# A change to a kernel

A Trainium2 kernel in raw Bass. Each change is traced through the code before it is run; then its result is given, and at the end why.

## The inputs

From the reference program:

~~~python
kernel_name = 'mk_seq_postln_d2_jaxref_r8_98fd07'
~~~

The reference program's inputs, by name, type and shape:

~~~text
L0_attn_hidden_states: float32 [1, 1024, 512]
L0_attn_w_q_down: float32 [512, 192]
L0_attn_w_q_up_nope: float32 [192, 4096]
L0_attn_w_q_up_rope: float32 [192, 2048]
L0_attn_w_kv_down: float32 [512, 64]
L0_attn_w_k_rope: float32 [512, 64]
L0_attn_w_uk: float32 [4096, 64]
L0_attn_w_uv: float32 [4096, 64]
L0_attn_w_out: float32 [4096, 512]
L0_ffn_W: float32 [512, 512]
L0_ffn_b: float32 [512]
L0_ffn_A: float32 [64, 512]
L0_ffn_B: float32 [512, 64]
L0_ffn_gate_w: float32 [4, 512]
L0_ffn_gate_b: float32 [4]
L1_attn_w_qkv: float32 [1536, 512]
L1_attn_q_ln_w: float32 [512]
L1_attn_q_ln_b: float32 [512]
L1_attn_k_ln_w: float32 [512]
L1_attn_k_ln_b: float32 [512]
L1_attn_w_out: float32 [512, 512]
L1_ffn_ln_w: float32 [512]
L1_ffn_gate_w: float32 [1792, 512]
L1_ffn_up_w: float32 [1792, 512]
L1_ffn_down_w: float32 [512, 1792]
~~~

## The kernel

This version passes the check below. Parts that the changes do not touch are left out, as marked.

~~~python
from contextlib import ExitStack
import numpy as np
import concourse.bass as bass
from concourse import mybir
F32 = mybir.dt.float32
F32R = mybir.dt.float32r
BF16 = mybir.dt.bfloat16
ACT = mybir.ActivationFunctionType
ALU = mybir.AluOpType
AX = mybir.AxisListType
P = 128
S = 1024
D = 512
ST = S // P
DK = D // P
BANK = 512
NEG = -3.0e38
H0, QL, KVL, DN, DR, DV = 32, 192, 64, 128, 64, 128
PAIRS = H0 // 2
SCALE0 = float(1.0 / np.sqrt(np.float32(DN + DR)))
SWAPS = ((slice(64, 96), slice(96, 128)), (slice(96, 128), slice(64, 96)))
def rope_tables():
    freqs = np.float32(1.0) / np.float32(10000.0) ** (np.arange(0, DR, 2, dtype=np.float32) / np.float32(DR))
    wavelengths = np.float32(2.0 * np.pi) / freqs
    ramp = np.clip((wavelengths / np.float32(4096.0) - np.float32(1.0)) / np.float32(31.0), 0, 1).astype(np.float32)
    inv = (freqs / (np.float32(1.0) - ramp + ramp * np.float32(40.0))).astype(np.float32)
    f = np.arange(S, dtype=np.float32)[None, :] * inv[:, None]
    cos, sin = np.cos(f).astype(np.float32), np.sin(f).astype(np.float32)
    return np.tile(cos, (4, 1)), np.concatenate([-sin, sin, -sin, sin])
class Alloc:
    def __init__(self, nc, ctx):
        self.nc, self.ctx = nc, ctx
    def sb(self, name, shape, dt=F32):
        return self.ctx.enter_context(self.nc.sbuf_tensor(name, shape, dt))
    def ps(self, name, shape, dt=F32):
        return self.ctx.enter_context(self.nc.psum_tensor(name, shape, dt))
    def sem(self, name):
        return self.ctx.enter_context(self.nc.semaphore(name))
def from_one(eng, sem, value):
    if not (isinstance(value, int) and value <= 0):
        eng.wait_ge(sem, value)
def three(pe, out, terms, start=True, stop=True):
    for n, (l, r) in enumerate(terms):
        last = pe.matmul(out, l, r, start=start and n == 0, stop=stop and n == len(terms) - 1)
    return last
class PairWeights:
    NWQ, NWO = 4, 2
    def __init__(self, al, io):
        self.io = io
        self.nope = al.sb("nope_t", [P, 2, QL])
        self.wuk, self.wuv = al.sb("wuk", [P, 2, KVL]), al.sb("wuv", [P, 2, KVL])
        self.wout = al.sb("wout", [P, 2, D])
        self.wa_f, self.wb_f = al.sb("wa_f", [P, 2 * P]), al.sb("wb_f", [QL - P, 2 * P])
        self.wq_in, self.wo_in = al.sem("b_wq_in"), al.sem("b_wo_in")
# ... lines 55 to 64 left out
def stage_latent(nc, io, keep):
    with ExitStack() as ctx:
        al = Alloc(nc, ctx)
# ... lines 68 to 76 left out
        pj = [al.ps(f"pj{i}", [P, BANK]) for i in range(3)]
        pc = al.ps("pc", [P, ST, KVL])
        x_in, wd_in = [keep.x_in, al.sem("a_x_in1")], al.sem("a_wd_in")
        const_ok, xT_ps, xTh_ok, xTl_ok = (al.sem(n) for n in ("a_const", "a_xT_ps", "a_xTh", "a_xTl"))
        wdh_ok, wdl_ok = al.sem("a_wdh"), al.sem("a_wdl")
        proj_ps, act_ev, dve_ev = al.sem("a_proj"), al.sem("a_act_ev"), al.sem("a_dve_ev")
        kf_ok, kh_ok = al.sem("a_kf"), al.sem("a_kh")
        ckv_ps, done = al.sem("a_ckv_ps"), al.sem("a_done")
        tiles = [(QL, P), (0, P), (P, QL - P)]
        with nc.Block() as block:
# ... lines 87 to 101 left out
            def _(pool):
                pool.memset(keep.ident[:], 0.0).then_inc(const_ok, 1)
                pool.memset(keep.ident_b[:], 0.0).then_inc(const_ok, 1)
                pool.memset(keep.mask[:], 0.0).then_inc(const_ok, 1)
                pool.memset(keep.mask_t[:], 0.0).then_inc(const_ok, 1)
                pool.wait_ge(const_ok, 4)
                for m in (keep.ident, keep.ident_b):
                    pool.affine_select(out=m[:], in_=m[:], compare_op=ALU.not_equal, fill=1.0, base=0,
                                       pattern=[[-1, P]], channel_multiplier=1).then_inc(const_ok, 1)
                pool.affine_select(out=keep.mask[:], in_=keep.mask[:], compare_op=ALU.is_ge, fill=NEG, base=0,
                                   pattern=[[-1, P]], channel_multiplier=1).then_inc(const_ok, 1)
                pool.affine_select(out=keep.mask_t[:], in_=keep.mask_t[:], compare_op=ALU.is_ge, fill=NEG, base=0,
                                   pattern=[[1, P]], channel_multiplier=-1).then_inc(const_ok, 1)
            @block.tensor
            def _(pe):
# ... lines 117 to 125 left out
                for n in range(2):
                    pe.wait_ge(xTl_ok, 4 * n + 4)
                    half = slice(n * BANK, (n + 1) * BANK)
                    for t, (c, m) in enumerate(tiles):
# ... lines 130 to 136 left out
                        three(pe, pj[t][0:m, :], terms).then_inc(proj_ps, 1)
# ... lines 138 to 142 left out
            def _(act):
# ... lines 144 to 146 left out
                for n in range(2):
                    half = slice(n * BANK, (n + 1) * BANK)
# ... lines 149 to 161 left out
            def _(dve):
# ... lines 163 to 170 left out
                rope = slice(64, 128)
                for n in range(2):
                    half = slice(n * BANK, (n + 1) * BANK)
                    dve.wait_ge(proj_ps, 3 * n + 1)
                    dve.tensor_tensor(k_f[rope, half], pj[0][rope, :], keep.cos[rope, half], ALU.mult).then_inc(dve_ev, 1)
                    for to, at in SWAPS:
                        dve.scalar_tensor_tensor(out=k_sw[to, half], in0=pj[0][at, :], scalar=-1.0, in1=keep.sin[at, half],
# ... lines 178 to 191 left out
def stage_mla(nc, io, keep):
    with ExitStack() as ctx:
        al = Alloc(nc, ctx)
# ... lines 195 to 203 left out
        probs = [al.sb(f"probs{i}", [P, S]) for i in range(4)]
        nmax, ssum = al.sb("nmax0", [P, 4]), al.sb("ssum", [P, 2 * ST])
        rinv, rT, rb = al.sb("rinv", [P, 2, ST]), al.sb("rT", [2, S]), al.sb("rb", [P, S])
        pt = [al.sb(f"pt{g}", [P, 2, 4 * (g + 1), BANK]) for g in range(2)]
# ... lines 208 to 210 left out
        sc = [al.ps(f"sc{i}", [P, S]) for i in range(2)]
        tb = [al.ps(f"tb{i}", [P, 4, P]) for i in range(2)]
        mb = [al.ps(f"mb{i}", [P, BANK]) for i in range(2)]
        names = ("scores negmax exp inv pt_ps pt_act pt_dve pv olat_h olat_l wlat_ps wlat_ev "
                 "wsplit qp qrot qadd turned qh ql wo_ps wo_h op").split()
        (scores, negmax, exped, inv, pt_ps, pt_act, pt_dve, pv, olat_h, olat_l, wlat_ps, wlat_ev,
         wsplit, qp, qrot, qadd, turned_ok, qh_ok, ql_ok, wo_ps, woh_ok, op) = (al.sem("b_" + n) for n in names)
        mb_read, rb_in, rope_sw = ([al.sem(f"b_{n}{i}") for i in range(2)] for n in ("mb_read", "rb_in", "rope_sw"))
# ... lines 219 to 228 left out
        WORK = {0: [("out", 0)], 1: [("out", 1), ("sums", 1)], 2: [("values", 1), ("latent", 0)],
                3: [("values", 2), ("out", 2)], 4: [("out", 3), ("values", 3)], 5: [("query", 0)], 6: [("query", 1)],
                7: [("out", 4), ("out", 5)], 8: [("query", 2)], 9: [("query", 3), ("sums", 0)], 10: [("out", 6), ("out", 7)],
                11: [("out_weights", 0)], 12: [("values", 0)]}
# ... lines 233 to 235 left out
        DVE_WORK = {0: [("invert", 1), ("out", 0)], 1: [("out", 1), ("sums", 1)], 3: [("out", 2)],
                    4: [("out", 3), ("values", 3)], 7: [("out", 4), ("out", 5)], 8: [("invert", 0)],
                    9: [("sums", 0)], 10: [("out", 6), ("out", 7)], 11: [("out_weights", 0)], 12: [("values", 0)]}
# ... lines 239 to 242 left out
        BANK_OF = {"sums": (0, 0), "latent": (0,), "out_weights": (1,), "out": OUT_BANK, "query": (0, 1, 0, 1),
                   "values": (0, 1, 1, 1)}
        def pair_of(kind, k):
            if kind in ("latent", "query", "split_query", "lower_weights", "rope", "load_q"):
                return 1
            late = kind == "out" or (kind == "values" and k > 0) or (kind in ("sums", "invert", "split_out", "lower_out") and k == 1)
# ... lines 249 to 253 left out
        def reads(rnd, kind, k):
            b = BANK_OF[kind][k]
            same = lambda r: [w for n in range(NS) for w in works(WORK, r, n)
                              if BANK_OF[w[0]][w[1]] == b and w not in (("values", 1), ("values", 2))]
            if not isinstance(rnd, int):
                return rnd * len(same(1)) + (reads(1, kind, k) - len(same(1)))
            return sum(len(same(r)) for r in range(-1, rnd)) + same(rnd).index((kind, k)) + 1
        def shape_of(rnd):
            return rnd if isinstance(rnd, int) else 1
        def rounds(eng, before, steps, after):
            before()
            steps(0, 0)
            with eng.Fori(0, (PAIRS - 2) // 2) as i:
                steps(i * 2 + 1, 1)
                steps(i * 2 + 2, 0)
            steps(PAIRS - 1, 1)
            after()
        def buffer_free(g):
            before = [m for m in range(g) if TB[m] == TB[g]]
            last, back = (before[-1], 0) if before else (max(m for m in range(NG) if TB[m] == TB[g]), 1)
            return ON_DVE[last], sum(ON_DVE[m] == ON_DVE[last] for m in range(last + 1)), back
        with nc.Block() as block:
            @block.sync
            def _(sp):
                def sums(rnd, p, g):
                    sp.wait_ge(mb_read[0], reads(rnd, "sums", g))
                    half = slice(g * BANK, (g + 1) * BANK)
                    for e in range(2):
                        sp.dma_start(rb[64 * e:64 * e + 64, half],
                                     rT[e:e + 1, half].unsqueeze(1).to_broadcast([1, 64, BANK])).then_inc(rb_in[g], 16)
# ... lines 284 to 294 left out
                def rope(rnd, r, k):
                    half = slice(k * BANK, (k + 1) * BANK)
# ... lines 297 to 317 left out
            def _(pe):
# ... lines 319 to 328 left out
                def query(rnd, r, k):
# ... lines 330 to 333 left out
                    cols, half = slice(t * P, (t + 1) * P), slice(h * BANK, (h + 1) * BANK)
                    three(pe, mb[k % 2][:], [
# ... lines 336 to 338 left out
                def score(p, n, u):
                    i, e = n // 2, n % 2
                    from_one(pe, exped, NS * p + n - 1)
                    if n < 2:
                        pe.wait_ge(qh_ok, 2 * p + e + 1)
                        pe.wait_ge(ql_ok, 2 * p + e + 1)
                    if n == 1 and isinstance(p, int) and p == 0:
                        pe.wait_ge(keep.x_in, K2)
                    k_h, k_l = ((keep.k_h, keep.k_l), (keep.k2_h, keep.k2_l))[e]
                    rows = slice(i * P, (i + 1) * P)
                    width = (i + 1) * P
                    for c0 in range(0, width, BANK):
                        w = min(BANK, width - c0)
                        keys = slice(c0, c0 + w)
                        diagonal = c0 + w == width
                        last = three(pe, sc[n % 2][:, keys], [
                            (q_h[u][e][:, rows], k_h[:, keys]), (q_h[u][e][:, rows], k_l[:, keys]),
                            (q_l[u][e][:, rows], k_h[:, keys])], stop=not diagonal)
                        if diagonal:
                            last = pe.matmul(sc[n % 2][:, width - P:width], keep.ident_b[:], keep.mask[:],
                                             start=False, stop=True)
                    last.then_inc(scores, 1)
                def turn(p, n):
                    pe.wait_ge(exped, NS * p + n + 1)
                    for g, (m, j0, nb) in enumerate(groups):
                        if m == n:
                            on_dve, count, back = buffer_free(g)
                            per_round = NDVE if on_dve else NACT
                            if not (back and isinstance(p, int) and p == 0):
                                pe.wait_ge(pt_dve if on_dve else pt_act, per_round * (p - back) + count)
                            for b in range(nb):
                                last = pe.transpose(tb[TB[g]][:, b, :], probs[n % 4][:, (j0 + b) * P:(j0 + b + 1) * P],
# ... lines 371 to 378 left out
                def values(rnd, p, k):
                    g = 0 if k == 0 else 1
                    blocks = (range(4), range(2), range(2, 4), range(4, 8))[k]
                    if k < 2:
                        pe.wait_ge(pt_act, NACT * p + (8 if g == 0 else NACT))
                        bank_free(rnd, "values", 0 if k == 0 else 3)
                    if k == 3:
                        pe.wait_ge(pt_dve, NDVE * p + NDVE)
                    for j in blocks:
                        off = max(0, j - 4 * g) * P
                        for e in range(2):
                            last = pe.matmul(mb[g][64 * e:64 * e + 64, off:BANK], keep.ckv[:, j, :],
                                             pt[g][:, e, j, off:BANK], start=(j == 0), stop=(j == 4 * g + 3))
                    if k in (0, 3):
                        last.then_inc(pv, 1)
# ... lines 394 to 399 left out
                def out(rnd, p, j):
# ... lines 401 to 405 left out
                    rows = slice(j * P, (j + 1) * P)
                    three(pe, mb[OUT_BANK[j]][:], [(ol_h[:, rows], wo_h[:]), (ol_h[:, rows], wo_l[:]),
                                             (ol_l[:, rows], wo_h[:])]).then_inc(op, 1)
                work = {"latent": latent, "query": query, "values": values, "sums": sums, "out_weights": out_weights, "out": out}
# ... lines 410 to 430 left out
            def _(act):
# ... lines 432 to 441 left out
                def query(rnd, r, k):
                    t, h = QUERIES[k]
                    half = slice(h * BANK, (h + 1) * BANK)
# ... lines 445 to 455 left out
                def split_out(rnd, p, g):
                    act.wait_ge(mb_read[g], reads(rnd, "values", 3 * g))
                    from_one(act, op, 8 * p - (0 if g else 4))
                    act.copy(ol_h[:, g * BANK:(g + 1) * BANK], ol_f[:, g * BANK:(g + 1) * BANK]).then_inc(olat_h, 1)
                def split_query(rnd, r, e, u):
                    act.wait_ge(mb_read[1], reads(rnd, "query", 3))
                    act.wait_ge(qadd, 4 * r + 4)
                    act.copy(q_h[1 - u][e][:], q_f[e][:]).then_inc(qh_ok, 1)
                def exp(p, n):
                    act.wait_ge(negmax, NS * p + n + 1)
                    if n in (0, 8):
                        from_one(act, inv, 2 * p - (1 if n == 0 else 0))
                    w, s = (n // 2 + 1) * P, n % 4
                    act.activation(probs[s][:, 0:w], sc[n % 2][:, 0:w], ACT.Exp, bias=nmax[:, s:s + 1],
                                   accum_out=ssum[:, n:n + 1]).then_inc(exped, 1)
                def turned(p, n):
                    i, e = n // 2, n % 2
                    for g, (m, j0, nb) in enumerate(groups):
                        if m == n and not ON_DVE[g]:
                            act.wait_ge(pt_ps, NG * p + g + 1)
                            act.copy(pt[i // 4][:, e, j0:j0 + nb, (i % 4) * P:(i % 4 + 1) * P],
                                     tb[TB[g]][:, 0:nb, :]).then_inc(pt_act, 1)
# ... lines 478 to 502 left out
            def _(dve):
                def invert(rnd, p, g):
                    dve.wait_ge(exped, NS * p + ST * (g + 1))
                    from_one(dve, turned_ok, 2 * p + g - 1)
                    dve.reciprocal(rinv[:, g, :], ssum[:, ST * g:ST * (g + 1)]).then_inc(inv, 1)
                def sums(rnd, p, g):
                    dve.wait_ge(turned_ok, 2 * p + g + 1)
                    from_one(dve, rb_in[g], 32 * p)
                    dve.tensor_copy(rT[:, g * BANK:(g + 1) * BANK], mb[0][0:2, :]).then_inc(mb_read[0], 1)
                def values(rnd, p, k):
                    g = 0 if k == 0 else 1
                    dve.wait_ge(pv, 2 * p + g + 1)
                    dve.wait_ge(rb_in[g], 32 * (p + 1))
                    from_one(dve, olat_l, 2 * p + g - 1)
                    half = slice(g * BANK, (g + 1) * BANK)
                    dve.tensor_tensor(ol_f[:, half], mb[g][:], rb[:, half], ALU.mult).then_inc(mb_read[g], 1)
                def out_weights(rnd, p, k):
                    dve.wait_ge(woh_ok, p + 1)
                    dve.tensor_tensor(wo_l[:], mb[1][:], wo_h[:].bitcast(F32), ALU.subtract).then_inc(mb_read[1], 1)
                def out(rnd, p, j):
                    dve.wait_ge(op, 8 * p + j + 1)
                    dve.tensor_tensor(keep.x[:, j, :], mb[OUT_BANK[j]][:], keep.x[:, j, :],
                                      ALU.add).then_inc(mb_read[OUT_BANK[j]], 1)
                def row_max(p, n):
                    dve.wait_ge(scores, NS * p + n + 1)
                    dve.tensor_reduce(nmax[:, n % 4:n % 4 + 1], sc[n % 2][:, 0:(n // 2 + 1) * P], AX.X, ALU.max,
                                      negate=True).then_inc(negmax, 1)
                def turned(p, n):
                    i, e = n // 2, n % 2
                    for g, (m, j0, nb) in enumerate(groups):
                        if m == n and ON_DVE[g]:
                            dve.wait_ge(pt_ps, NG * p + g + 1)
                            dve.tensor_copy(pt[i // 4][:, e, j0:j0 + nb, (i % 4) * P:(i % 4 + 1) * P],
                                            tb[TB[g]][:, 0:nb, :]).then_inc(pt_dve, 1)
                work = {"invert": invert, "sums": sums, "values": values, "out_weights": out_weights, "out": out}
# ... lines 538 to 558 left out
            def _(pool):
# ... lines 560 to 566 left out
                def lower_out(rnd, p, g):
                    half = slice(g * BANK, (g + 1) * BANK)
# ... lines 569 to 571 left out
                def rope(rnd, r, k):
                    half = slice(k * BANK, (k + 1) * BANK)
# ... lines 574 to 593 left out
class Norm:
    def __init__(self, al, name, n):
# ... lines 596 to 598 left out
        self.st_ok, self.root_ok, self.x_ok = (al.sem(f"{name}_{s}") for s in ("st", "root", "x"))
# ... lines 600 to 615 left out
RANKS = (8, 16, 32, 64)
MR = RANKS[-1]
NR = len(RANKS)
# ... lines 619 to 621 left out
def stage_route(nc, io, keep):
    with ExitStack() as ctx:
        al = Alloc(nc, ctx)
        w_f, ag_f, b_f = al.sb("c_w", [P, DK, D]), al.sb("c_ag", [MR + NR, D]), al.sb("c_b", [P, DK, MR])
        bias, gate_b = al.sb("c_bias", [P, D]), al.sb("c_gate_b", [P, NR])
# ... lines 627 to 639 left out
        w_in, b_in, tr_ps, tr_h, tr_l, ag_ps, ag_ev, route, biased, out_ps, out_ev = (
            al.sem("c_" + n) for n in names.split())
        jobs = [([w_f[:, t, k * P:(k + 1) * P] for k in range(DK)], (wT_h, wT_l), slice(t * P, (t + 1) * P)) for t in range(DK)]
        jobs += [([ag_f[:, k * P:(k + 1) * P] for k in range(DK)], (agT_h, agT_l), slice(0, MR + NR))]
        jobs += [([b_f[:, t, :] for t in range(DK)], (bT_h, bT_l), slice(0, P))]
        JX = len(jobs)
        jobs += [([keep.x[:, j, k * P:(k + 1) * P] for k in range(DK)], (xT_h, xT_l), slice(j * P, (j + 1) * P)) for j in range(ST)]
        JL = len(jobs)
        jobs += [([ag[:, 4 * n + t, 0:MR] for t in range(4)], (loT_h[:, 4 * n:4 * n + 4], loT_l[:, 4 * n:4 * n + 4]),
                  slice(0, P)) for n in range(2)]
# ... lines 650 to 652 left out
        with nc.Block() as block:
            @block.sync
            def _(sp):
# ... lines 656 to 659 left out
                sp.dma_start(bias[:], io["L0_ffn_b"].partition_broadcast(P)).then_inc(b_in, 16)
                sp.dma_start(gate_b[:], io["L0_ffn_gate_b"].partition_broadcast(P)).then_inc(b_in, 16)
                sp.dma_start(keep.wqkv, io["L1_attn_w_qkv"].rearrange("(t p) n -> p t n", p=P)).then_inc(keep.wqkv_in, 16)
                for n, name in enumerate(("q_ln_w", "q_ln_b", "k_ln_w", "k_ln_b")):
                    sp.dma_start(keep.qk_ln[:, n, :], io["L1_attn_" + name].partition_broadcast(P)).then_inc(keep.ln_in, 16)
            @block.tensor
            def _(pe):
# ... lines 667 to 679 left out
                for n in range(2):
# ... lines 681 to 686 left out
                    three(pe, po[n][0:MR + NR, :], terms).then_inc(ag_ps, 1)
# ... lines 688 to 719 left out
            def _(act):
                def split(n):
                    rows, cols = shape(n)
                    act.wait_ge(tr_ps, n + 1)
                    dst = jobs[n][1][0]
                    act.copy(dst[:, :, jobs[n][2]], tr[n % 2][0:cols, :, 0:rows]).then_inc(tr_h, 1)
# ... lines 726 to 730 left out
                for n in range(2):
                    act.wait_ge(ag_ps, n + 1)
                    act.copy(ag_t[:, n * BANK:(n + 1) * BANK], po[n][0:MR + NR, :]).then_inc(ag_ev, 1)
# ... lines 734 to 740 left out
            def _(dve):
                def split(n):
                    rows, cols = shape(n)
                    dst_h, dst_l = jobs[n][1]
                    dve.wait_ge(tr_h, n + 1)
                    dve.tensor_tensor(dst_l[:, :, jobs[n][2]], tr[n % 2][0:cols, :, 0:rows],
                                      dst_h[:, :, jobs[n][2]].bitcast(F32), ALU.subtract).then_inc(tr_l, 1)
# ... lines 748 to 757 left out
                split(JL - 1)
# ... lines 759 to 765 left out
                dve.tensor_reduce(top[:], scores, AX.X, ALU.max).then_inc(route, 1)
# ... lines 767 to 772 left out
                for r in range(1, NR):
                    c0, c1 = RANKS[r - 1], RANKS[r]
                    dve.tensor_tensor(ag[:, :, c0:c1], ag[:, :, c0:c1],
                                      less[:, :, r - 1:r].to_broadcast([P, ST, c1 - c0]), ALU.mult).then_inc(route, 1)
                for n in range(JL, JL + 2):
                    split(n)
# ... lines 779 to 789 left out
            def _(pool):
                pool.wait_ge(b_in, 32)
                for j in range(ST):
                    pool.wait_ge(tr_ps, JX + j + 1)
                    pool.tensor_tensor(keep.x[:, j, :], keep.x[:, j, :], bias[:], ALU.add).then_inc(biased, 1)
def stage_qkv(nc, io, keep):
    with ExitStack() as ctx:
        al = Alloc(nc, ctx)
# ... lines 798 to 805 left out
        tr_ps, tr_h, tr_l, out_ps, clip, scaled_q, scaled_k, done = (al.sem("d_" + n) for n in names.split())
        jobs = [([keep.x[:, j, k * P:(k + 1) * P] for k in range(DK)], xT_h, xT_l, slice(j * P, (j + 1) * P)) for j in range(ST)]
        jobs += [([keep.wqkv[:, t, k * P:(k + 1) * P] for k in range(DK)], wT_h, wT_l, slice(t * P, (t + 1) * P)) for t in range(NW)]
        order = [(j, c) for c in range(2) for j in range(ST)] + [(j, 2) for j in range(ST)]
        dest = (keep.q, keep.k, keep.v)
        with nc.Block() as block:
# ... lines 812 to 815 left out
            def _(pe):
                pe.wait_ge(keep.wqkv_in, 16)
                for n, (src, h, l, cols) in enumerate(jobs):
# ... lines 819 to 823 left out
                for n, (j, c) in enumerate(order):
# ... lines 825 to 828 left out
                    rows, cols = slice(j * P, (j + 1) * P), slice(c * D, (c + 1) * D)
# ... lines 830 to 833 left out
                    three(pe, po[n % 4][:], terms).then_inc(out_ps, 1)
            @block.scalar
            def _(act):
                for n, (src, h, l, cols) in enumerate(jobs):
# ... lines 838 to 841 left out
            def _(dve):
                for n, (src, h, l, cols) in enumerate(jobs):
                    dve.wait_ge(tr_h, n + 1)
                    dve.tensor_tensor(l[:, :, cols], tr[n % TURNS][:], h[:, :, cols].bitcast(F32), ALU.subtract).then_inc(tr_l, 1)
                for n, (j, c) in enumerate(order):
# ... lines 847 to 866 left out
            def _(pool):
                pool.dma_start(keep.masks[:], io["half_masks"]).then_inc(keep.masks_ok, 16)
# ... lines 869 to 875 left out
HG = 4
GROUPS = H1 // HG
EX = 16
KR = 64
BUFS = 3
def alibi_rows():
    m = np.arange(1, H1 + 1, dtype=np.float32) * np.float32(8.0 / H1)
    slope = np.float32(1.0) / np.power(np.float32(2.0), m)
    bits = slope.view(np.uint32)
    slope_h = ((bits + np.uint32(0x800)) & np.uint32(0xFFFFF000)).view(np.float32)
    slope_l = slope - slope_h
    q, k = (np.zeros((GROUPS, 2, EX, 2, S), np.float32) for _ in range(2))
    pos = np.arange(S, dtype=np.float32)
    sh, sl = (x.reshape(GROUPS, 2, 2).transpose(0, 2, 1)[..., None] for x in (slope_h, slope_l))
    k[:, :, 0] = k[:, :, 1] = 1.0
    q[:, :, 2], q[:, :, 3], q[:, :, 4], q[:, :, 5] = sh, sl, -pos, -pos
    k[:, :, 2], k[:, :, 3], k[:, :, 4], k[:, :, 5] = pos, pos, sh, sl
    return q, k
def half_masks():
    r, c = np.arange(P)[:, None] % KR, np.arange(P)[None, :]
    out = np.zeros((P, 6, P), np.float32)
    for b in range(2):
        row = r + KR * b
        out[:, b], out[:, 2 + b], out[:, 4 + b] = c == row, np.where(c > row, NEG, 0.0), np.where(row > c, NEG, 0.0)
    return out
CHUNKS = [(j, half) for half in range(2) for j in range(4 * (half + 1))]
NC = len(CHUNKS)
E_STEPS = HG * NC
M_UNITS = [(s, i, half) for i in reversed(range(ST)) for half in range(i // 4 + 1) for s in range(HG // 2)]
NM = len(M_UNITS)
AHEAD = 4
def chunk_cols(c):
    j, half = CHUNKS[c]
    first = max(j * P, half * BANK)
    return first, (half + 1) * BANK - first
def m_cols(n):
    s, i, half = M_UNITS[n]
    return half * BANK, min((i + 1) * P, (half + 1) * BANK) - half * BANK
def alibi_order():
# ... lines 915 to 918 left out
    for g in range(GROUPS):
        ahead = [("m", g + 1, n) for n in range(AHEAD, NM)] if g + 1 < GROUPS else []
        if g + 1 < GROUPS:
            ahead += [("top", g + 1, 0)]
        if g + 2 < GROUPS:
            ahead += [("m", g + 2, 0), ("rows", g + 1, 0)] + [("m", g + 2, n) for n in range(1, AHEAD)]
        elif g + 1 < GROUPS:
# ... lines 926 to 929 left out
        done, total = 0, sum(chunk_cols(c)[1] * HG for c in range(NC))
        at = 0
        for c in range(NC):
            for h in range(HG):
                order.append(("e", g, HG * c + h))
                done += chunk_cols(c)[1]
                while at < len(ahead) and at * total <= done * len(ahead):
                    order.append(ahead[at])
                    at += 1
# ... lines 939 to 944 left out
            elif g > 0:
                order.append(("pv", g - 1, NC - 1))
            if c == 2 and g > 0:
                order.append(("back", g - 1, 0))
        order += ahead[at:]
    return order + [("pv", GROUPS - 1, NC - 1), ("out", GROUPS - 1, 1), ("back", GROUPS - 1, 0)]
def stage_alibi(nc, io, keep):
    with ExitStack() as ctx:
        al = Alloc(nc, ctx)
        qT, kT = ([al.sb(f"{n}T{b}", [P, 2, S], F32R) for b in range(BUFS)] for n in "qk")
        alibi_in = [al.sem(f"e_alibi_in{b}") for b in range(BUFS)]
        ident2, mask_m, mask_e = keep.masks[:, 0:2, :], keep.masks[:, 2:4, :], keep.masks[:, 4:6, :]
        early = keep.gated_early[:].rearrange("p t c d -> p (t c d)")
        more = al.sb("stage", [P, 2, S])
        stages = [early[:, n * S:(n + 1) * S] for n in range(6)] + [more[:, n, :] for n in range(2)]
        vx = [al.sb(f"vx{u}", [P, ST, HG, 32]) for u in range(2)]
        RING, SLOTS = 3, 3
        probs = [al.sb(f"l1_probs{i}", [P, HG, BANK]) for i in range(RING)]
        pm = [al.sb(f"pm{u}", [P, HG, ST, 2]) for u in range(2)]
        nmax, nmax_h = al.sb("nmax", [P, HG, ST]), al.sb("nmax_h", [P, HG, ST], F32R)
        nmax_hl = al.sb("nmax_hl", [P, HG, 2, ST])
        mT = al.sb("mT", [HG * 2 * ST, P], F32R)
        oT = al.sb("oT", [P, S])
        rsum = al.sb("rsum", [P, ST, HG])
        sm = [al.ps(f"l1_sm{i}", [P, 2, BANK]) for i in range(2)]
        banks = al.ps("l1_banks", [P, SLOTS, BANK])
        pv = al.ps("l1_pv", [P, BANK])
        names = ("ones vx_ok turned high freed scores joined nmaxh split rows_ps rows_in sE exped pv_ps oT_ok "
                 "back recip")
        (ones, vx_ok, turned, high, freed, scores, joined, nmaxh_ok, split, rows_ps, rows_in, sE, exped, pv_ps,
         oT_ok, back_ps, recip) = (al.sem("e_" + n) for n in names.split())
        moved = [al.sem(f"e_moved{b}") for b in range(BUFS)]
        ROWS = 16 * 2 * HG
        MOVES = 16 * 6 * HG
        order = alibi_order()
        slot_kinds = ("build", "m", "rows", "back")
        uses = {item: n for n, item in enumerate(x for x in order if x[0] in slot_kinds)}
        def stage(chunk, which):
            return stages[4 * (chunk % 2) + which]
        def slot(item):
            return sm[uses[item] % 2]
        def cols(w, g, j=slice(None)):
            return w[:, j, g * (HG * HD1):(g + 1) * (HG * HD1)].rearrange("p j (h c) -> p j h c", h=HG)
        def half_rows(h):
            return slice(KR * (h % 2), KR * (h % 2) + KR)
        with nc.Block() as block:
            @block.sync
            def _(sp):
                def move(g):
                    chunk, b = g // 2, g % BUFS
                    sp.wait_ge(freed, uses["build", chunk, 1] + 1)
                    if g >= BUFS:
                        sp.wait_ge(sE, E_STEPS * (g - BUFS + 1))
                    for h in range(HG):
                        src = slice(KR * (g % 2) + HD1 * h, KR * (g % 2) + HD1 * (h + 1))
                        for dst, which in ((qT[b], (0, 0, 1)), (kT[b], (2, 3, 2))):
                            for n, w in enumerate(which):
# ... lines 1002 to 1004 left out
                def maxima(g):
                    sp.wait_ge(freed, uses["rows", g, 0] + 1)
                    for h in range(HG):
                        for c in range(2):
                            src = (2 * h + c) * ST
                            sp.dma_start(qT[g % BUFS][KR * (h % 2) + c:KR * (h % 2) + c + 1, h // 2, :].bitcast(F32),
# ... lines 1011 to 1014 left out
                for g in range(GROUPS):
                    if g >= 1 and g + 2 < GROUPS:
                        move(g + 2)
                    if g == GROUPS - 2:
                        sp.wait_ge(moved[(GROUPS - 2) % BUFS], MOVES * ((GROUPS - 2) // BUFS + 1))
                        sp.wait_ge(moved[(GROUPS - 1) % BUFS], MOVES * ((GROUPS - 1) // BUFS + 1))
                        prefetch_gated(sp, io, keep)
                    if g + 1 < GROUPS:
                        maxima(g + 1)
            @block.tensor
            def _(pe):
# ... lines 1026 to 1035 left out
                def m(g, n):
                    s, i, half = M_UNITS[n]
                    c0, w = m_cols(n)
                    b, diagonal = g % BUFS, c0 + w == (i + 1) * P
# ... lines 1040 to 1044 left out
                    for par in range(2):
                        r = half_rows(par)
                        last = pe.matmul(dst[:, par, 0:w], qT[b][r, s, i * P:(i + 1) * P], kT[b][r, s, c0:c0 + w],
                                         start=True, stop=not diagonal)
                    if diagonal:
                        for z in range(2):
                            for par in range(2):
                                r = half_rows(par)
                                last = pe.matmul(dst[:, par, w - P:w], ident2[r, z, :], mask_m[r, z, :], start=False, stop=z == 1)
                    last.then_inc(scores, 1)
                def rows(g):
                    slot_free(("rows", g, 0))
                    pe.wait_ge(split, g + 1)
                    pe.transpose(slot(("rows", g, 0))[0:HG * 2 * ST, 0, 0:P], nmax_hl[:].rearrange("p h c i -> p (h c i)"),
                                 keep.ident[:]).then_inc(rows_ps, 1)
                def e(g, n):
                    c, h = n // HG, n % HG
                    j, half = CHUNKS[c]
                    q0, w = chunk_cols(c)
                    b, r, at = g % BUFS, half_rows(h), (E_STEPS * g + n) % SLOTS
                    if n == 0:
                        pe.wait_ge(rows_in, ROWS * (g + 1))
                    from_one(pe, exped, E_STEPS * g + n + 1 - SLOTS)
                    diagonal = q0 == j * P
                    last = pe.matmul(banks[:, at, 0:w], kT[b][r, h // 2, j * P:(j + 1) * P], qT[b][r, h // 2, q0:q0 + w],
                                     start=True, stop=not diagonal)
                    if diagonal:
                        for z in range(2):
                            last = pe.matmul(banks[:, at, 0:P], ident2[r, z, :], mask_e[r, z, :], start=False, stop=z == 1)
                    last.then_inc(sE, 1)
                def values(g, c):
                    j, half = CHUNKS[c]
                    q0, w = chunk_cols(c)
                    pe.wait_ge(exped, E_STEPS * g + HG * (c + 1))
                    if c == 0:
                        pe.wait_ge(vx_ok, g + 1)
                    if j == 0:
                        from_one(pe, oT_ok, 2 * g + half)
                    for h in range(HG):
                        last = pe.matmul(pv[32 * h:32 * h + 32, q0 - half * BANK:q0 - half * BANK + w], vx[g % 2][:, j, h, :],
                                         probs[(NC * g + c) % RING][:, h, 0:w], start=(j == 0), stop=(j == 4 * half + 3))
                    last.then_inc(pv_ps, 1)
                def back(g):
                    slot_free(("back", g, 0))
                    pe.wait_ge(oT_ok, 2 * g + 2)
                    dst = slot(("back", g, 0))[:].rearrange("p b c -> p (b c)")
                    for j in range(ST):
                        last = pe.transpose(dst[:, j * P:(j + 1) * P], oT[:, j * P:(j + 1) * P], keep.ident[:])
                    last.then_inc(back_ps, 1)
                pe.wait_ge(keep.masks_ok, 16)
                for kind, g, n in order:
# ... lines 1096 to 1103 left out
                    elif kind == "pv":
                        values(g, n)
                    elif kind == "back":
                        back(g)
            @block.scalar
            def _(act):
# ... lines 1110 to 1117 left out
                def exp(g, n):
                    c, h = n // HG, n % HG
                    act.wait_ge(sE, E_STEPS * g + n + 1)
                    if h == 0:
                        from_one(act, pv_ps, NC * g + c - RING + 1)
                    w = chunk_cols(c)[1]
                    act.activation(probs[(NC * g + c) % RING][:, h, 0:w], banks[:, (E_STEPS * g + n) % SLOTS, 0:w],
                                   ACT.Exp).then_inc(exped, 1)
                def out(g, half):
                    act.wait_ge(pv_ps, NC * g + (NC if half else 4))
                    if half == 0:
                        from_one(act, back_ps, g)
                    act.copy(oT[:, half * BANK:(half + 1) * BANK], pv[:]).then_inc(oT_ok, 1)
# ... lines 1131 to 1138 left out
            def _(dve):
# ... lines 1140 to 1144 left out
                def m(g, n):
# ... lines 1146 to 1148 left out
                    dve.tensor_reduce(pm[g % 2][:, 2 * s:2 * s + 2, i, half], slot(("m", g, n))[:, :, 0:w], AX.X, ALU.max,
                                      negate=True).then_inc(freed, 1)
                def top(g):
# ... lines 1152 to 1155 left out
                    part = pm[g % 2]
                    dve.tensor_copy(nmax[:, :, 0:4], part[:, :, 0:4, 0]).then_inc(joined, 1)
                    dve.tensor_tensor(nmax[:, :, 4:8], part[:, :, 4:8, 0], part[:, :, 4:8, 1], ALU.min).then_inc(joined, 1)
                    dve.wait_ge(joined, 2 * g + 2)
                    dve.tensor_copy(nmax_h[:], nmax[:]).then_inc(nmaxh_ok, 1)
                    dve.wait_ge(nmaxh_ok, g + 1)
                    dve.tensor_copy(nmax_hl[:, :, 0, :], nmax_h[:].bitcast(F32))
                    dve.tensor_tensor(nmax_hl[:, :, 1, :], nmax[:], nmax_h[:].bitcast(F32), ALU.subtract).then_inc(split, 1)
                def rows(g):
                    from_one(dve, rows_in, ROWS * g)
                    dve.wait_ge(rows_ps, g + 1)
                    dve.tensor_copy(mT[:], slot(("rows", g, 0))[0:HG * 2 * ST, 0, 0:P]).then_inc(freed, 1)
                def back(g):
                    dve.wait_ge(back_ps, g + 1)
                    byhead = slot(("back", g, 0))[:].rearrange("p b c -> p (b c)").rearrange("p (j h c) -> p j h c", j=ST, h=HG)
                    if g > 0:
                        dve.wait_ge(freed, uses["back", g - 1, 0] + 1)
                    dve.reciprocal(rsum[:], byhead[:, :, :, HD1]).then_inc(recip, 1)
                    dve.wait_ge(recip, g + 1)
                    dve.tensor_tensor(cols(keep.attn, g), byhead[:, :, :, 0:HD1],
                                      rsum[:].unsqueeze(3).to_broadcast([P, ST, HG, HD1]), ALU.mult).then_inc(freed, 1)
                for kind, g, n in order:
# ... lines 1178 to 1185 left out
                    elif kind == "back":
                        back(g)
            @block.gpsimd
            def _(pool):
                def load_rows(g):
                    for dst, src in ((qT[g % BUFS], "alibi_q"), (kT[g % BUFS], "alibi_k")):
                        for par in range(2):
                            pool.dma_start(dst[KR * par:KR * par + EX, :, :], io[src][g, par]).then_inc(alibi_in[g % BUFS], 16)
                def values(g, u):
                    pool.tensor_copy(vx[u][:, :, :, 0:HD1], cols(keep.v, g)).then_inc(vx_ok, 1)
                for g in range(BUFS):
                    load_rows(g)
                for u in range(2):
                    pool.memset(vx[u][:], 0.0).then_inc(ones, 1)
                    pool.wait_ge(ones, 2 * u + 1)
                    pool.memset(vx[u][:, :, :, HD1:HD1 + 1], 1.0).then_inc(ones, 1)
                    pool.wait_ge(ones, 2 * u + 2)
                    values(u, u)
                for g in range(1, GROUPS - 1):
                    pool.wait_ge(sE, E_STEPS * g)
                    if g + 2 < GROUPS:
                        load_rows(g + 2)
                    pool.wait_ge(pv_ps, NC * g)
                    values(g + 1, (g + 1) % 2)
IM = 1792
IT = IM // P
EARLY = (0, 1, IT - 1)
def gated_weight(keep, t, c):
    return keep.gated_early[:, EARLY.index(t), c, :] if t in EARLY else keep.gated_late[:, t - 2, c, :]
def gated_load(t):
    return 0 if t in EARLY else min(t // 2, (IT - len(EARLY)) // 2)
def gated_landed(t):
    return 16 * sum(gated_load(x) == gated_load(t) for x in range(IT))
def load_gated(sp, io, keep, t):
    dst = keep.gated_early[:, EARLY.index(t)] if t in EARLY else keep.gated_late[:, t - 2]
# ... lines 1221 to 1225 left out
class Rows:
    def __init__(self, al, name, n, roots):
# ... lines 1228 to 1231 left out
        self.st_ok, self.var_ok, self.root_ok, self.inv_ok, self.x_ok = (
            al.sem(f"{name}_{s}") for s in ("st", "var", "root", "inv", "x"))
# ... lines 1234 to 1237 left out
    def apply(self, act, t, x):
        act.activation(x, x, ACT.Identity, bias=self.shift[:, t:t + 1], scale=self.inv[:, 0, t:t + 1]).then_inc(self.x_ok, 1)
EPS = 1e-5
def stage_gated(nc, io, keep, result):
    with ExitStack() as ctx:
        al = Alloc(nc, ctx)
# ... lines 1244 to 1247 left out
        keep.gated_late = al.sb("gated_late", [P, IT - len(EARLY), 3, D])
        lnw, spare = al.sb("lnw", [P, D]), al.sb("spare", [P, 1])
        wall_h, wall_l = al.sb("wall_h", [P, 6, D], F32R), al.sb("wall_l", [P, 6, D], F32R)
        ex, den, act_f = (al.sb(n, [P, BANK]) for n in ("ex", "den", "act_f"))
        a_h, a_l = ([al.sb(f"a_{part}{i}", [P, BANK], F32R) for i in range(2)] for part in "hl")
        n3 = [Rows(al, f"n3{half}", HT, 2) for half in "ab"]
        n4 = [Rows(al, f"n4{half}", HT, 1) for half in "ab"]
        pg, pu = ([al.ps(f"h_{n}{i}", [P, BANK]) for i in range(2)] for n in "gu")
# ... lines 1256 to 1259 left out
        (ln_in, woh_act, woh_dve, wol, tr_ps, tr_h, tr_l, out_ps, added, added_late, nx, guh, gul, dh, dl, gu, ex_ok,
         den_ok, rec_ok, sil_ok, af_ok, ah_ok, al_ok, down, fin, late, stored) = (al.sem("h_" + n) for n in names.split())
        FIRST_T = 3
        RING = (pg[0], pu[0], pg[1], pu[1])
        def turn_bank(n):
            return RING[n % 4] if n < ST + HT else pg[1 - (FIRST_T + n - ST - HT) % 2]
        def turn_cols(n):
            j = n % ST
            return slice(j * P, (j + 1) * P)
# ... lines 1269 to 1274 left out
        def token_tile(j):
            return slice(j * P, (j + 1) * P)
        def late_buf(j):
            return (den, act_f)[j % 2]
        with nc.Block() as block:
# ... lines 1280 to 1292 left out
            def _(pe):
# ... lines 1294 to 1298 left out
                def project(j):
# ... lines 1300 to 1306 left out
                    three(pe, pd[j % 4][:], terms, stop=False)
                    if j == 0:
                        pe.wait_ge(wol, DK)
                    three(pe, pd[j % 4][:], [(xT_h[:, k, rows], woT_l[:, k, :]) for k in range(DK)],
# ... lines 1311 to 1314 left out
                def hidden(n, c):
                    cols = slice((n // IT) * BANK, (n // IT + 1) * BANK)
# ... lines 1317 to 1319 left out
                    for k in range(DK):
                        b = slice(k * P, (k + 1) * P)
                        h, l = w_h(n, c)[:, b], w_l(n, c)[:, b]
                        terms += [(h, xT_h[:, k, cols]), (h, xT_l[:, k, cols]), (l, xT_h[:, k, cols])]
                    three(pe, (pg, pu)[c][n % 2][:], terms).then_inc(gu, 1)
                def down_tile(n, j):
                    rows, u = token_tile(j), n % 2
                    return three(pe, pd[j][:], [(a_h[u][:, rows], w_h(n, 2)), (a_l[u][:, rows], w_h(n, 2)),
# ... lines 1328 to 1377 left out
            def _(act):
                def split(n):
                    act.wait_ge(tr_ps, n + 1)
                    act.copy(xT_h[:, :, turn_cols(n)], blocks(turn_bank(n))).then_inc(tr_h, 1)
# ... lines 1382 to 1403 left out
                def exp(n):
# ... lines 1405 to 1407 left out
                    act.activation(ex[:], pg[n % 2][:], ACT.Exp, scale=-1.0).then_inc(ex_ok, 1)
# ... lines 1409 to 1450 left out
                for j in range(4):
                    act.activation(ex[:, token_tile(j)], pg[LAST % 2][:, token_tile(j)], ACT.Exp, scale=-1.0).then_inc(ex_ok, 1)
# ... lines 1453 to 1486 left out
            def _(dve):
                def split(n):
                    dve.wait_ge(tr_h, n + 1)
                    cols = turn_cols(n)
                    dve.tensor_tensor(xT_l[:, :, cols], blocks(turn_bank(n)), xT_h[:, :, cols].bitcast(F32),
                                      ALU.subtract).then_inc(tr_l, 1)
# ... lines 1493 to 1513 left out
                def step(n):
# ... lines 1515 to 1517 left out
                    if FIRST_T <= n < FIRST_T + HT:
                        split(ST + HT + n - FIRST_T)
# ... lines 1520 to 1581 left out
                for j in range(ST):
                    split(j)
# ... lines 1584 to 1593 left out
                for j in range(2):
                    split(ST + j)
# ... lines 1596 to 1598 left out
                for j in range(2, HT):
                    split(ST + j)
# ... lines 1601 to 1625 left out
def program(nc, io, out, upto=9):
    with ExitStack() as ctx:
        al = Alloc(nc, ctx)
        keep = Kept()
        keep.x = al.sb("x_tok", [P, ST, D])
        keep.ident, keep.ident_b = al.sb("ident", [P, P]), al.sb("ident_b", [P, P], BF16)
        keep.mask, keep.mask_t = al.sb("mask", [P, P], BF16), al.sb("mask_t", [P, P], BF16)
        with ExitStack() as layer0:
# ... lines 1634 to 1640 left out
            keep.x_in = a0.sem("a_x_in0")
# ... lines 1642 to 1645 left out
        with ExitStack() as layer1:
            a1 = Alloc(nc, layer1)
            keep.q = a1.sb("l1_q", [P, ST, D])
            keep.gated_early = a1.sb("gated_early", [P, D // P, 3, D])
            keep.wqkv = keep.gated_early[:].rearrange("p t c d -> p (t c) d")
            keep.gated_in = [a1.sem(f"gated_in{i}") for i in range(1 + (IT - len(EARLY)) // 2)]
            keep.wo_f, keep.wo_in = a1.sb("wo_f", [P, DK, D]), a1.sem("l1_wo_in")
            keep.attn = keep.q
            with ExitStack() as heads:
                a2 = Alloc(nc, heads)
                keep.k, keep.v = (a2.sb("l1_" + n, [P, ST, D]) for n in "kv")
                keep.masks, keep.masks_ok = a2.sb("half_masks", [P, 6, P], BF16), a2.sem("masks_ok")
                with ExitStack() as proj:
                    a3 = Alloc(nc, proj)
                    keep.qk_ln = a3.sb("qk_ln", [P, 4, D])
                    keep.wqkv_in, keep.ln_in = a3.sem("wqkv_in"), a3.sem("ln_in")
                    if upto >= 2:
                        stage_route(nc, io, keep)
                    if upto >= 3:
                        stage_qkv(nc, io, keep)
                if upto >= 3:
# ... lines 1667 to 1669 left out
_NAMES = {n.split("_", 2)[2] if n.startswith("L0_attn") else n: n for n in [
# ... lines 1671 to 1674 left out
def layout(inputs):
    arrays = {"x": np.ascontiguousarray(inputs["L0_attn_hidden_states"])}
    for short, name in _NAMES.items():
        arrays[short] = np.ascontiguousarray(inputs[name])
    arrays["nope_by_dim"] = np.ascontiguousarray(inputs["L0_attn_w_q_up_nope"].reshape(QL, H0, DN).transpose(2, 1, 0))
    arrays["rope_pairs"] = np.ascontiguousarray(inputs["L0_attn_w_q_up_rope"].reshape(QL, PAIRS, 2, DR)[:, :, ::-1].reshape(QL, H0 * DR))
    arrays["cos"], arrays["sin"] = rope_tables()
    arrays["alibi_q"], arrays["alibi_k"] = alibi_rows()
    arrays["half_masks"] = half_masks()
    arrays["l1_wo_T"] = np.ascontiguousarray(inputs["L1_attn_w_out"].reshape(D, DK, P).transpose(2, 1, 0))
    gate, up = (inputs["L1_ffn_" + n].reshape(IT, P, DK, P).transpose(0, 3, 2, 1).reshape(IT, P, D) for n in ("gate_w", "up_w"))
    down = inputs["L1_ffn_down_w"].T.reshape(IT, P, D)
    arrays["gated"] = np.ascontiguousarray(np.stack([gate, up, down], axis=2))
# ... lines 1688 to 1699 left out
~~~

## The check

Each version is built for the chip and then run in the instruction-level simulator with its race detector on. The run must end, and the outputs must be finite and agree with the reference within bounds. A version can fail by a data race, a semaphore race, a deadlock, NaN or inf, wrong values, a read of memory that it has not written, or a refusal by the build. The simulator fills memory that was never written with NaN and refuses most reads of bytes that still belong to an earlier tile. The race detector takes semaphore waits and drains, with what follows from them, as order. Queue order serves between TensorE's matmuls and transposes, except in the row-tile case below; on another engine it does not order a compute instruction's write after an earlier compute instruction's read, whatever the distance. It also counts as data races, when nothing orders them, two engines on one PSUM bank and 32-partition quadrant, reads included; two matmuls from different row tiles of one tiling mode into one bank and quadrant; and two Pool instructions in which different Q7 cores both read or both write the same 16 partitions, the cores being counted from each operand's start partition. A wait on an engine's compute instruction covers its earlier compute instructions. Most reads of SBUF or PSUM bytes last written under another tensor's name are refused, padding included.

## Change 1, to the kernel above

~~~diff
--- before.py
+++ after.py
@@ -893,14 +893,15 @@
     return q, k
 def half_masks():
     r, c = np.arange(P)[:, None] % KR, np.arange(P)[None, :]
-    out = np.zeros((P, 6, P), np.float32)
+    out = np.zeros((P, 4, P), np.float32)
     for b in range(2):
         row = r + KR * b
-        out[:, b], out[:, 2 + b], out[:, 4 + b] = c == row, np.where(c > row, NEG, 0.0), np.where(row > c, NEG, 0.0)
+        out[:, b], out[:, 2 + b] = c == row, np.where(c > row, NEG, 0.0)
     return out
 CHUNKS = [(j, half) for half in range(2) for j in range(4 * (half + 1))]
 NC = len(CHUNKS)
 E_STEPS = HG * NC
+DIAGONAL = [c for c, (j, half) in enumerate(CHUNKS) if j // 4 == half]
 M_UNITS = [(s, i, half) for i in reversed(range(ST)) for half in range(i // 4 + 1) for s in range(HG // 2)]
 NM = len(M_UNITS)
 AHEAD = 4
@@ -953,7 +954,7 @@
         al = Alloc(nc, ctx)
         qT, kT = ([al.sb(f"{n}T{b}", [P, 2, S], F32R) for b in range(BUFS)] for n in "qk")
         alibi_in = [al.sem(f"e_alibi_in{b}") for b in range(BUFS)]
-        ident2, mask_m, mask_e = keep.masks[:, 0:2, :], keep.masks[:, 2:4, :], keep.masks[:, 4:6, :]
+        ident2, mask_m = keep.masks[:, 0:2, :], keep.masks[:, 2:4, :]
         early = keep.gated_early[:].rearrange("p t c d -> p (t c d)")
         more = al.sb("stage", [P, 2, S])
         stages = [early[:, n * S:(n + 1) * S] for n in range(6)] + [more[:, n, :] for n in range(2)]
@@ -970,9 +971,9 @@
         banks = al.ps("l1_banks", [P, SLOTS, BANK])
         pv = al.ps("l1_pv", [P, BANK])
         names = ("ones vx_ok turned high freed scores joined nmaxh split rows_ps rows_in sE exped pv_ps oT_ok "
-                 "back recip")
+                 "back recip cleared")
         (ones, vx_ok, turned, high, freed, scores, joined, nmaxh_ok, split, rows_ps, rows_in, sE, exped, pv_ps,
-         oT_ok, back_ps, recip) = (al.sem("e_" + n) for n in names.split())
+         oT_ok, back_ps, recip, cleared) = (al.sem("e_" + n) for n in names.split())
         moved = [al.sem(f"e_moved{b}") for b in range(BUFS)]
         ROWS = 16 * 2 * HG
         MOVES = 16 * 6 * HG
@@ -1065,17 +1066,15 @@
                     if n == 0:
                         pe.wait_ge(rows_in, ROWS * (g + 1))
                     from_one(pe, exped, E_STEPS * g + n + 1 - SLOTS)
-                    diagonal = q0 == j * P
-                    last = pe.matmul(banks[:, at, 0:w], kT[b][r, h // 2, j * P:(j + 1) * P], qT[b][r, h // 2, q0:q0 + w],
-                                     start=True, stop=not diagonal)
-                    if diagonal:
-                        for z in range(2):
-                            last = pe.matmul(banks[:, at, 0:P], ident2[r, z, :], mask_e[r, z, :], start=False, stop=z == 1)
-                    last.then_inc(sE, 1)
+                    pe.matmul(banks[:, at, 0:w], kT[b][r, h // 2, j * P:(j + 1) * P], qT[b][r, h // 2, q0:q0 + w],
+                              start=True, stop=True).then_inc(sE, 1)
                 def values(g, c):
                     j, half = CHUNKS[c]
                     q0, w = chunk_cols(c)
-                    pe.wait_ge(exped, E_STEPS * g + HG * (c + 1))
+                    if c in DIAGONAL:
+                        pe.wait_ge(cleared, len(DIAGONAL) * g + DIAGONAL.index(c) + 1)
+                    else:
+                        pe.wait_ge(exped, E_STEPS * g + HG * (c + 1))
                     if c == 0:
                         pe.wait_ge(vx_ok, g + 1)
                     if j == 0:
@@ -1201,12 +1200,20 @@
                     pool.memset(vx[u][:, :, :, HD1:HD1 + 1], 1.0).then_inc(ones, 1)
                     pool.wait_ge(ones, 2 * u + 2)
                     values(u, u)
-                for g in range(1, GROUPS - 1):
-                    pool.wait_ge(sE, E_STEPS * g)
-                    if g + 2 < GROUPS:
+                def clear(g, c):
+                    p = probs[(NC * g + c) % RING][:, :, 0:P]
+                    pool.wait_ge(exped, E_STEPS * g + HG * (c + 1))
+                    pool.affine_select(out=p, in_=p, compare_op=ALU.is_ge, fill=0.0, base=0, pattern=[[0, HG], [1, P]],
+                                       channel_multiplier=-1).then_inc(cleared, 1)
+                for g in range(GROUPS):
+                    if 1 <= g < GROUPS - 2:
+                        pool.wait_ge(sE, E_STEPS * g)
                         load_rows(g + 2)
-                    pool.wait_ge(pv_ps, NC * g)
-                    values(g + 1, (g + 1) % 2)
+                    for c in DIAGONAL:
+                        clear(g, c)
+                        if c == 2 and 1 <= g < GROUPS - 1:
+                            pool.wait_ge(pv_ps, NC * g)
+                            values(g + 1, (g + 1) % 2)
 IM = 1792
 IT = IM // P
 EARLY = (0, 1, IT - 1)
@@ -1654,7 +1661,7 @@
             with ExitStack() as heads:
                 a2 = Alloc(nc, heads)
                 keep.k, keep.v = (a2.sb("l1_" + n, [P, ST, D]) for n in "kv")
-                keep.masks, keep.masks_ok = a2.sb("half_masks", [P, 6, P], BF16), a2.sem("masks_ok")
+                keep.masks, keep.masks_ok = a2.sb("half_masks", [P, 4, P], BF16), a2.sem("masks_ok")
                 with ExitStack() as proj:
                     a3 = Alloc(nc, proj)
                     keep.qk_ln = a3.sb("qk_ln", [P, 4, D])
~~~

### Trace

1. Hunks in order.
 - `half_masks()` shrinks from 6 planes to 4; the transposed mask goes. `DIAGONAL` is new.
 - `mask_e` is dropped from the views of `keep.masks`.
 - One new semaphore, `cleared`.
 - `e` on TensorE: the mask matmuls into `banks[:, at, 0:P]` go; one matmul increments `sE`. `values` on TensorE waits `cleared` for diagonal chunks and `exped` otherwise.
 - Pool: new `clear` with `affine_select` on `probs[...][:, :, 0:P]`; the loop now covers every group.
 - `keep.masks` becomes `[P, 4, P]`.

2. Shapes. The array, the tile and the views agree at 4 planes: `ident2` is 0:2 and `mask_m` is 2:4. The loading line `pool.dma_start(keep.masks[:], io["half_masks"])` names the whole tile, so it carries 4 planes and still adds 16 to `masks_ok`. The fp32 to bf16 cast stays on the Pool queue, where the Trainium skill's DMA page puts casts. `mask_e` has no printed reader left.

3. `DIAGONAL`. `CHUNKS` is (0..3, half 0) and then (0..7, half 1). `j // 4 == half` gives c = 0, 1, 2, 3, 8, 9, 10, 11, eight entries. For j=5, half=1: c=9, q0 = max(640, 512) = 640 = j*P, so the diagonal block is columns 0:128 of the chunk. For c=4, j=0, half=1: q0 = 512, not diagonal. This matches the old `diagonal = q0 == j * P`.

4. Is the select oriented right? `probs` has keys on partitions and queries on columns, since the matmul takes `kT` as stationary and `qT` as moving. The value is column minus partition, kept where it is at least 0, so query >= key stays. The old plane put NEG where `row > c`, the same triangle. The pattern `[[0, HG], [1, P]]` fits the free shape (4, 128). The operand is SBUF fp32, legal for GpSimd. Orientation closes.

5. Order around `probs`. `clear(g, c)` waits `exped >= 48*g + 4*(c+1)`; for g=0, c=0 that is 4, all four heads. TensorE then waits `cleared >= 8*g + index + 1`: c=0 gives 1, c=8 gives 5, and g=1, c=11 gives 16. The columns past 128, written by ScalarE, are covered through the Pool wait. Reuse: `exp(g, c)` at h=0 waits `pv_ps >= 12*g + c - 2`, so chunk 3 waits for values of chunk 0, which itself waited for the clear. Does ScalarE overwrite a slot that Pool still edits? No, since `pv_ps` follows `cleared`. The first clear reads bytes that ScalarE wrote under the same tensor name. Chunk 11 has w = 128, so 0:128 is inside the written width.

6. Pool neighbours. All operands of Pool's compute instructions here start at partition 0, so each Q7 core keeps its own 16 partitions. Consecutive clears touch different ring slots; a revisit of a slot is separated by the `exped` wait that follows from `pv_ps`. `cleared` has one incrementing engine, with the thresholds reached in order.

7. Does the new Pool order deadlock? At g=1 Pool reaches `load_rows(3)` after clear(0, 11), which needs `exped` 48. That exp needs `pv_ps` 9, values of chunk 8, which needs `cleared` 5, already behind it. Then `sE >= 48` holds. Inside g=1, after clear(1, 2), Pool waits `pv_ps >= 12`: the last values of group 0, which need `cleared` 8. Clear(1, 2) needs exp of chunk 2, which itself waits `pv_ps` 12. Nothing there waits on clear(1, 3). `values(g+1)` runs for g = 1..GROUPS-2 and `load_rows(g+2)` for g = 1..GROUPS-3, as before. The `vx` write after the read by group g-1 keeps its `pv_ps` wait. Some lines of `alibi_order` are left out; the printed `elif g > 0` places the last values of g-1 before group g's later chunks. No cycle is seen.

8. TensorE bank use. With the mask matmuls gone, each `e` step is one start matmul into slot `at`, still behind `from_one(pe, exped, ...)`. Removing them takes no wait with it.

9. What does exp now see above the diagonal? Before, NEG made those scores hugely negative, so exp gave 0. Now ScalarE takes the raw score minus the row maximum, and that maximum is still causal, since `m` keeps `mask_m`. The bias rows give slope*pos_k (q rows 2, 3 against k rows 2, 3) minus slope*pos_q (rows 4, 5). For key > query this is positive and grows with distance.

10. Its size. `move` takes HG slices of HD1 from a KR=64 half, so 4*HD1 = 64 and HD1 = 16; EX + 3*16 = 64 agrees. H1 = 512/16 = 32. The first slope is 2^(-0.25) = 0.841. Within a block the distance reaches 127: 0.841*127 = 106.8. fp32 exp overflows above about 88.7. The content part of the score less the causal row maximum would have to be below -18 to hold that under the limit. The query and key go through normalisation and scaling (lines left out), so a shift of a few units is expected. Distances from about 108 up exceed the limit in head 0, and the second slope, 0.707, gives 89.8 at distance 127.

11. Does the select cure this? It replaces those entries by 0.0 rather than multiplying, so the inf does not reach the value matmul, and the final output would be right. The inf is nevertheless written to `probs` by the ScalarE `Exp`, in group 0, chunk 0, head 0, before any clear. The Trainium skill's ScalarE page says out-of-range inputs take a saturation result per function; it does not promise a finite one for exp.

12. Weighing. Semaphores, triangle, ring and Pool order close. The riskiest new access is the Pool read-modify-write of `probs`, closed by the `exped` wait and TensorE's `cleared` wait. What stays open is the exp of unmasked scores near +105, which gives inf on the way on every schedule. If only outputs are tested for finiteness, the version would pass; the check lists NaN or inf as a failure, and the overflow is numerically almost certain. The forecast is an inf at the first diagonal exp.

Verdict before the run: it produces NaN or inf (chance of passing: 27 in 100).

### Result

The version produced NaN or inf.

~~~text
NonfiniteError: dt.float32@l1_banks_set:[[1536, 128], [1, 512]]_acted has 186 nonfinite elements, 0.2838134765625%
~~~

## Trying a fix

Steps 9, 10 and 12 found this fault: with the `mask_e` matmuls gone, Exp reads raw later-key scores from `l1_banks`, up to about 0.841 * 127 = 106.8 above the row's own key. The message's 186 nonfinite of 128 * 512 elements is its 0.2838 percent. A uniform downward shift per query cancels in `rsum`.

~~~diff
--- before.py
+++ after.py
@@ -889,4 +889,5 @@
     sh, sl = (x.reshape(GROUPS, 2, 2).transpose(0, 2, 1)[..., None] for x in (slope_h, slope_l))
     k[:, :, 0] = k[:, :, 1] = 1.0
+    q[:, :, 0] = 48.0
     q[:, :, 2], q[:, :, 3], q[:, :, 4], q[:, :, 5] = sh, sl, -pos, -pos
     k[:, :, 2], k[:, :, 3], k[:, :, 4], k[:, :, 5] = pos, pos, sh, sl
~~~

Row 0 meets a row of ones in `m`, so `nmax` becomes minus (maximum + 48); `maxima` then overwrites row 0 before `e`. Allowed exponents peak at -48, later keys near 59, leaving about 30 for content. The denominator, near e^-48 or larger, and the useful weights stay normal fp32, and the factor cancels. Pool's select stays. Risks are a little rounding and a left-out reader of row 0, or an order fault that the overflow hid. Chance of passing: 84 in 100.

The patched version passed the check.

The run confirms that a downward shift of 48 through row 0 cures the overflow for the check, with Pool's `affine_select` kept and TensorE's mask matmuls still gone; the patched version was not run on a chip. It gives up range: weights below about e^-39 of their row's largest are no longer normal fp32. The pass covers these inputs; the content margin of about 30 rests on left-out normalisation lines.

## Why change 1 failed

The deciding rule comes from the message (`_acted`): the result of a ScalarE activation must be finite, even where a later instruction overwrites it. Before the change, `mask_e` protected these lines, by making the scores of later keys hugely negative before `Exp`. By the code, `clear` replaces each such entry by 0.0 before the value matmul, so on a chip the output is likely unharmed (not run).

On a chip. Only the checker objects to this; by the code and the pages no harm to the result on a chip follows (not run).

The trace in hindsight. Steps 9 to 11 decided it. Step 10's "about 108" comes after it allows a shift of a few units; by bias alone 88.7/0.841 = 105.5, so with no shift 106 and up would overflow. That shift rested on left-out normalisation lines. The diagonals from 109 up hold 19·20/2 = 190 entries and those from 110 up hold 171, so the count of 186 fits a typical shift of about 3: one shift for all entries would give 190 from about 2.1 to 2.9 and 171 from about 2.9 to 3.8.

Step 12's doubt whether only outputs are tested is settled: the check stops at the intermediate. Step 7 rested partly on left-out lines of `alibi_order`. The failing run stopped at the inf and did not test its order to the end; the patched version, which leaves that order alone, ran to the end and passed with the race detector on, which bears out steps 5 to 8.

To carry over. When a mask is moved from before an exp to after it, bound the unmasked argument against the exp limit, with the maximum that is actually subtracted: here a causal maximum and an alibi slope of 0.841 over 127 positions.
